# A change to a kernel

A Trainium2 kernel in Tile for eight cores. Each change is traced through the code before it is run; then its result is given, and at the end why.

## The kernel

This version passes the check below.

~~~python
import ml_dtypes
import numpy as np
from collections import deque
from contextlib import ExitStack
from concourse import bass, mybir
from concourse.libnrt import PhysicalAddress, logical_to_physical_core_id
from concourse.kernels.custom_comms.operand import get_peer_info
F32 = mybir.dt.float32
BF = mybir.dt.bfloat16
ALU = mybir.AluOpType
ACTF = mybir.ActivationFunctionType
AX = mybir.AxisListType
ET = mybir.EngineType
P = 128
SHIFT = 30.0
GROUPS = [list(range(8))]
def input_shard_spec():
    return {
        "x": (("core_a", "core_b"), "hbm", None),
        "ctx_768": (("core_a", "core_b"), "hbm", None),
    }
def _rope_tables():
    inv_freq = 1.0 / 10000.0 ** (np.arange(0, 32, 2, dtype=np.float32) / 32)
    t = np.arange(1024, dtype=np.float32)
    fr = np.einsum("i,j->ij", t, inv_freq).astype(np.float32)
    c, s = np.cos(fr), np.sin(fr)
    return np.ascontiguousarray(np.concatenate([c, c, -s, s], axis=-1).astype(ml_dtypes.bfloat16))
def _peer(arm, rank):
    base = arm.logical - arm.logical % 8
    phys = logical_to_physical_core_id(base + rank, arm.node_id_4)
    return get_peer_info(arm.pa, PhysicalAddress.from_phys(phys, node_id=arm.node_id_4))
def kernel(tc, ins, outs):
    nc = tc.nc
    out = outs[0]
    pid = nc.sync.partition_id()
    half = pid % 2
    x_d = ins["x"].rearrange("a t d -> (a t) d")
    ctx_d = ins["ctx_768"].rearrange("a t d -> (a t) d")
    rope = nc.inline_tensor(_rope_tables(), name="rope_tab")
    ident_d = nc.inline_tensor(np.eye(128).astype(ml_dtypes.bfloat16), name="ident_tab")
    with ExitStack() as es:
        sb = es.enter_context(tc.tile_pool(name="sb", bufs=1))
        wk2 = es.enter_context(tc.tile_pool(name="wk2", bufs=2))
        pP = es.enter_context(tc.tile_pool(name="pP", bufs=6))
        psS = es.enter_context(tc.psum_pool(name="psS", bufs=3))
        psA = es.enter_context(tc.psum_pool(name="psA", bufs=2))
        mhalf = sb.tile([P, 16], F32, name="mhalf")
        nc.gpsimd.memset(mhalf[:], -0.5)
        ident = sb.tile([P, P], BF, name="ident")
        gam = sb.tile([P, 4], F32, name="gam")
        bet = sb.tile([P, 4], F32, name="bet")
        nw = sb.tile([P, 4], F32, name="nw")
        bo = sb.tile([P, 512], BF, name="bo")
        x_sb = sb.tile([P, 4, 512], BF, name="x_sb")
        ctx_sb = sb.tile([P, 4, 384], BF, name="ctx_sb")
        wk_sb = sb.tile([P, 3, 1024], BF, name="wk_sb")
        wq_sb = sb.tile([P, 4, 1024], BF, name="wq_sb", tag="wq")
        wv_sb = sb.tile([P, 3, 1024], BF, name="wv_sb")
        wo_sb = sb.tile([P, 8, 512], BF, name="wo_sb")
        w1q_sb = sb.tile([P, 4, 512], BF, name="w1q_sb")
        w1kv_sb = sb.tile([P, 3, 1024], BF, name="w1kv_sb")
        w1o_sb = sb.tile([P, 4, 512], BF, name="w1o_sb")
        rtab = sb.tile([P, 4, 4, 16], BF, name="rtab")
        x_r = x_d[:, :].rearrange("(n p) d -> p n d", p=P)
        ctx_r = ctx_d[:, :].rearrange("(n p) d -> p n d", p=P)
        wk_r = ins["L0_xattn_Wk"].rearrange("(k p) n -> p k n", p=P)
        wq_r = ins["L0_xattn_Wq"].rearrange("(k p) n -> p k n", p=P)
        wv_r = ins["L0_xattn_Wv"].rearrange("(k p) n -> p k n", p=P)
        nc.sync.dma_start(x_sb[:, 0:2, :], x_r[:, 0:2, :])
        nc.scalar.dma_start(ident[:], ident_d[:, :])
        nc.scalar.dma_start(ctx_sb[:], ctx_r)
        with nc.allow_non_contiguous_dma(reason="small"):
            nc.gpsimd.dma_start(gam[:], ins["L0_xattn_gamma"].rearrange("(k p) -> p k", p=P))
            nc.gpsimd.dma_start(bet[:], ins["L0_xattn_beta"].rearrange("(k p) -> p k", p=P))
            nc.gpsimd.dma_start(nw[:], ins["L1_xattn_norm_w"].rearrange("(k p) -> p k", p=P))
        nc.sync.dma_start(wk_sb[:, :, 0:256], wk_r[:, :, 0:256])
        nc.scalar.dma_start(wq_sb[:, :, 0:256], wq_r[:, :, 0:256])
        nc.sync.dma_start(wv_sb[:, :, 0:512], wv_r[:, :, 0:512])
        nc.sync.dma_start(wk_sb[:, :, 256:1024], wk_r[:, :, 256:1024])
        nc.sync.dma_start(wq_sb[:, :, 256:1024], wq_r[:, :, 256:1024])
        nc.sync.dma_start(x_sb[:, 2:4, :], x_r[:, 2:4, :])
        nc.sync.dma_start(wv_sb[:, :, 512:1024], wv_r[:, :, 512:1024])
        nc.sync.dma_start(bo[:], ins["L0_xattn_bo"].rearrange("(o n) -> o n", o=1).broadcast_to([P, 512]))
        nc.sync.dma_start(rtab[:].rearrange("p n a b -> p n (a b)"),
                          rope[bass.ds(half * 512, 512), :].rearrange("(n p) c -> p n c", p=P))
        nc.sync.dma_start(w1kv_sb[:], ins["L1_xattn_wkv"].rearrange("(k p) n -> p k n", p=P))
        nc.sync.dma_start(wo_sb[:], ins["L0_xattn_Wo"].rearrange("(k p) n -> p k n", p=P))
        nc.sync.dma_start(w1q_sb[:], ins["L1_xattn_wq"].rearrange("(k p) n -> p k n", p=P))
        nc.sync.dma_start(w1o_sb[:], ins["L1_xattn_wout"].rearrange("(k p) n -> p k n", p=P))
        KN, VN = 4 * 512, 4 * 8 * 65
        ctxT = sb.tile([P, 3, 512], BF, name="ctxT")
        hT = sb.tile([P, 4, 512], BF, name="hT", tag="hT")
        KVo = [sb.tile([P, KN + VN], BF, name=f"KVo{g}") for g in range(2)]
        KVr = [sb.tile([P, KN + VN], BF, name=f"KVr{g}") for g in range(2)]
        QT = sb.tile([P, 8, 512], BF, name="QT")
        part = sb.tile([P, 8, 260], F32, name="part", tag="part")
        O = sb.tile([P, 4, 1024], BF, name="O", tag="O")
        OT = sb.tile([P, 8, 512], BF, name="OT", tag="OT")
        x1 = sb.tile([P, 4, 512], F32, name="x1")
        K1N, V1N = 4 * 512, 4 * 16 * 33
        KV1o = sb.tile([P, K1N + V1N], BF, name="KV1o")
        KV1r = sb.tile([P, K1N + V1N], BF, name="KV1r")
        Q1z = sb.tile([P, 4, 4, 2, 128], BF, name="Q1z")
        q1t = sb.tile([P, 4, 2, 512], BF, name="q1t")
        k1n = sb.tile([P, 4, 512], BF, name="k1n")
        D0 = sb.tile([P, 16, 4], F32, name="D0")
        D1 = sb.tile([P, 4, 16], F32, name="D1")
        def kt_ap(t, g, p4):
            return t[g][:, p4 * 512:(p4 + 1) * 512]
        def v_ap(t, g):
            return t[g][:, KN:KN + VN].rearrange("p (k h d) -> p k h d", k=4, d=65)
        def v1_ap(t):
            return t[:, K1N:K1N + V1N].rearrange("p (k h d) -> p k h d", k=4, d=33)
        for g in range(2):
            nc.vector.memset(v_ap(KVo, g)[:, :, :, 64:65], 1.0)
        nc.vector.memset(v1_ap(KV1o)[:, :, :, 32:33], 1.0)
        def ring(name, shape, dt):
            return psS.tile(shape, dt, name=name, tag="S")
        def ecopy(eng, dst, src):
            if eng == "a":
                nc.scalar.copy(dst, src)
            else:
                nc.vector.tensor_copy(dst, src)
        st = sb.tile([P, 4, 6], F32, name="st")
        mv = sb.tile([P, 4, 2], F32, name="mv")
        rstd = sb.tile([P, 4], F32, name="rstd")
        xh = sb.tile([P, 4, 512], BF, name="xh", tag="xh")
        def layernorm(b):
            for n in (2 * b, 2 * b + 1):
                nc.vector.bn_stats(st[:, n, :], x_sb[:, n, :])
                nc.vector.bn_aggr(mv[:, n, :], st[:, n, :])
            sl = slice(2 * b, 2 * b + 2)
            nc.vector.tensor_scalar(rstd[:, sl], mv[:, sl, 1], 1e-5, None, ALU.add)
            nc.gpsimd.tensor_tensor(rstd[:, sl], rstd[:, sl], mhalf[:, 0:2], ALU.pow)
            for n in (2 * b, 2 * b + 1):
                nc.vector.tensor_scalar(xh[:, n, :], x_sb[:, n, :], mv[:, n, 0:1], rstd[:, n:n + 1],
                                        ALU.subtract, ALU.mult)
        layernorm(0)
        def t_ctx():
            ps = ring("tp", [P, 2048], BF)
            for k in range(3):
                for n in range(4):
                    nc.tensor.transpose(ps[:, (k * 4 + n) * P:(k * 4 + n + 1) * P],
                                        ctx_sb[:, n, k * P:(k + 1) * P], ident[:])
            nc.scalar.copy(ctxT[:].rearrange("p k c -> p (k c)"), ps[:, 0:1536])
        def t_h(b, acts):
            ps = ring("tp", [P, 1024], BF)
            for k in range(4):
                for n in range(2):
                    nc.tensor.transpose(ps[:, (k * 2 + n) * P:(k * 2 + n + 1) * P],
                                        xh[:, 2 * b + n, k * P:(k + 1) * P], ident[:])
            for k in range(4):
                o, i = hT[:, k, b * 256:(b + 1) * 256], ps[:, k * 256:(k + 1) * 256]
                if k in acts:
                    nc.scalar.activation(o, i, ACTF.Identity, bias=bet[:, k:k + 1], scale=gam[:, k:k + 1])
                else:
                    nc.vector.tensor_scalar(o, i, gam[:, k:k + 1], bet[:, k:k + 1], ALU.mult, ALU.add)
        def q_proj(b, p0, np_, e):
            ps = ring("qp", [P, 4, 256], F32)
            for i in range(np_):
                p = p0 + i
                for k in range(4):
                    nc.tensor.matmul(ps[:, i, :], lhsT=wq_sb[:, k, p * P:(p + 1) * P],
                                     rhs=hT[:, k, b * 256:(b + 1) * 256], start=(k == 0), stop=(k == 3))
            ecopy(e, QT[:, p0:p0 + np_, b * 256:(b + 1) * 256], ps[:, 0:np_, :])
        def k_proj(p0, e):
            ps = ring("kp", [P, 2, 512], F32)
            for i in range(2):
                p = p0 + i
                for k in range(3):
                    nc.tensor.matmul(ps[:, i, :], lhsT=wk_sb[:, k, p * P:(p + 1) * P],
                                     rhs=ctxT[:, k, :], start=(k == 0), stop=(k == 2))
            o = (p0 % 4) * 512
            ecopy(e, KVo[p0 // 4][:, o:o + 1024], ps[:].rearrange("p a c -> p (a c)"))
        def v_proj(kt0, g, e):
            ps = ring("vp", [P, 2, 512], F32)
            for i in range(2):
                kt = kt0 + i
                for k in range(3):
                    nc.tensor.matmul(ps[:, i, :], lhsT=ctxT[:, k, kt * P:(kt + 1) * P],
                                     rhs=wv_sb[:, k, g * 512:(g + 1) * 512], start=(k == 0), stop=(k == 2))
            ecopy(e, v_ap(KVo, g)[:, kt0:kt0 + 2, :, 0:64], ps[:].rearrange("p a (h d) -> p a h d", d=64))
        def ot_tr(b):
            ps = ring("otp", [P, 8, 256], BF)
            for p in range(8):
                for n in range(2):
                    nc.tensor.transpose(ps[:, p, n * P:(n + 1) * P], O[:, 2 * b + n, p * P:(p + 1) * P], ident[:])
            nc.vector.tensor_copy(OT[:, :, b * 256:(b + 1) * 256], ps[:])
        rst = sb.tile([P, 4, 6], F32, name="rst")
        rmv = sb.tile([P, 4, 2], F32, name="rmv")
        rr = sb.tile([P, 4], F32, name="rr")
        xn = sb.tile([P, 4, 512], BF, name="xn", tag="xh")
        xnT = sb.tile([P, 4, 512], BF, name="xnT", tag="hT")
        def wo_proj(q):
            ps = ring("wo", [P, 512], F32)
            for p in range(8):
                nc.tensor.matmul(ps[:], lhsT=OT[:, p, q * P:(q + 1) * P], rhs=wo_sb[:, p, :],
                                 start=(p == 0), stop=(p == 7))
            nc.vector.scalar_tensor_tensor(x1[:, q, :], ps[:], 0.125, x1[:, q, :], ALU.mult, ALU.add)
            nc.vector.bn_stats(rst[:, q, :], x1[:, q, :])
            nc.vector.bn_aggr(rmv[:, q, :], rst[:, q, :])
            nc.vector.scalar_tensor_tensor(rr[:, q:q + 1], rmv[:, q, 0:1], rmv[:, q, 0:1], rmv[:, q, 1:2],
                                           ALU.mult, ALU.add)
            nc.vector.tensor_scalar(rr[:, q:q + 1], rr[:, q:q + 1], 1e-5, None, ALU.add)
            nc.gpsimd.tensor_tensor(rr[:, q:q + 1], rr[:, q:q + 1], mhalf[:, 0:1], ALU.pow)
            nc.vector.tensor_scalar(xn[:, q, :], x1[:, q, :], rr[:, q:q + 1], None, ALU.mult)
        def xn_tr(b):
            ps = ring("tp", [P, 1024], BF)
            for k in range(4):
                for n in range(2):
                    nc.tensor.transpose(ps[:, (k * 2 + n) * P:(k * 2 + n + 1) * P],
                                        xn[:, 2 * b + n, k * P:(k + 1) * P], ident[:])
            nc.vector.tensor_copy(xnT[:, :, b * 256:(b + 1) * 256], ps[:].rearrange("p (k c) -> p k c", k=4))
        def rope_norm(raw, tab, writes, qscale):
            t1 = wk2.tile([P, 512], BF, name="t1", tag="t1")
            t2 = wk2.tile([P, 512], BF, name="t2", tag="t2")
            ss = wk2.tile([P, 16], F32, name="ss", tag="ss")
            rn = wk2.tile([P, 16], F32, name="rn", tag="rn")
            rnb = wk2.tile([P, 16], BF, name="rnb", tag="rnb")
            r4 = raw[:].rearrange("p (h a d) -> p h a d", a=2, d=16)
            o4 = t2[:].rearrange("p (h a d) -> p h a d", a=2, d=16)
            cosb = tab[:, 0:2, :].rearrange("p a d -> p (a d)").unsqueeze(1).broadcast_to([P, 16, 32])
            nsb = tab[:, 2, :].unsqueeze(1).broadcast_to([P, 16, 16])
            psb = tab[:, 3, :].unsqueeze(1).broadcast_to([P, 16, 16])
            nc.vector.tensor_tensor(t1[:].rearrange("p (h d) -> p h d", d=32),
                                    raw[:].rearrange("p (h d) -> p h d", d=32), cosb, ALU.mult)
            nc.vector.tensor_tensor(o4[:, :, 0, :], r4[:, :, 1, :], nsb, ALU.mult)
            nc.vector.tensor_tensor(o4[:, :, 1, :], r4[:, :, 0, :], psb, ALU.mult)
            nc.vector.tensor_tensor(t1[:], t1[:], t2[:], ALU.add)
            nc.vector.tensor_tensor(t2[:], t1[:], t1[:], ALU.mult)
            nc.vector.tensor_reduce(ss[:], t2[:].rearrange("p (h d) -> p h d", d=32), AX.X, ALU.add)
            nc.vector.tensor_scalar(ss[:], ss[:], 1e-24, qscale, ALU.max, ALU.mult)
            nc.gpsimd.tensor_tensor(rn[:], ss[:], mhalf[:], ALU.pow)
            nc.vector.tensor_copy(rnb[:], rn[:])
            writes(t1, rnb)
        def kv1_proj(kt, e):
            ps = ring("k1p", [P, 2, 512], F32)
            for i in range(2):
                for k in range(3):
                    nc.tensor.matmul(ps[:, i, :], lhsT=ctxT[:, k, kt * P:(kt + 1) * P],
                                     rhs=w1kv_sb[:, k, i * 512:(i + 1) * 512], start=(k == 0), stop=(k == 2))
            def wr(t1, rnb):
                nc.vector.tensor_tensor(k1n[:, kt, :].rearrange("p (h d) -> p h d", d=32),
                                        t1[:].rearrange("p (h d) -> p h d", d=32),
                                        rnb[:].unsqueeze(2).broadcast_to([P, 16, 32]), ALU.mult)
            kv = wk2.tile([P, 512], BF, name="raw", tag="raw")
            nc.vector.tensor_copy(kv[:], ps[:, 0, :])
            ecopy(e, v1_ap(KV1o)[:, kt, :, 0:32], ps[:, 1, :].rearrange("p (h d) -> p h d", d=32))
            rope_norm(kv, rtab[:, kt], wr, 1.0)
        def k1_tr():
            ps = ring("k1t", [P, 2048], BF)
            for t in range(4):
                for j in range(4):
                    nc.tensor.transpose(ps[:, (t * 4 + j) * P:(t * 4 + j + 1) * P],
                                        k1n[:, j, t * P:(t + 1) * P], ident[:])
            nc.vector.tensor_copy(KV1o[:, 0:K1N], ps[:])
        def q1_proj(q):
            ps = ring("q1p", [P, 512], F32)
            for k in range(4):
                nc.tensor.matmul(ps[:], lhsT=xnT[:, k, q * P:(q + 1) * P], rhs=w1q_sb[:, k, :],
                                 start=(k == 0), stop=(k == 3))
            def wr(t1, rnb):
                for par in range(2):
                    nc.vector.tensor_tensor(
                        q1t[:, q, par, :].rearrange("p (h a d) -> p h a d", a=2, d=32)[:, :, par, :],
                        t1[:].rearrange("p (h a d) -> p h a d", a=2, d=32)[:, :, par, :],
                        rnb[:].rearrange("p (h a) -> p h a", a=2)[:, :, par].unsqueeze(2).broadcast_to([P, 8, 32]),
                        ALU.mult)
            raw = wk2.tile([P, 512], BF, name="raw", tag="raw")
            nc.vector.tensor_copy(raw[:], ps[:])
            rope_norm(raw, rtab[:, q], wr, 1.0 / 32.0)
        def q1_tr(q):
            ps = ring("q1tp", [P, 1024], BF)
            for i in range(8):
                t, par = i // 2, i % 2
                nc.tensor.transpose(ps[:, i * P:(i + 1) * P], q1t[:, q, par, t * P:(t + 1) * P], ident[:])
            nc.vector.tensor_copy(Q1z[:, q].rearrange("p t a c -> p (t a c)"), ps[:])
        O1 = sb.tile([P, 4, 512], BF, name="O1", tag="xh")
        O1T = sb.tile([P, 4, 512], BF, name="O1T", tag="hT")
        yb = sb.tile([P, 4, 512], BF, name="yb")
        evs = {}
        def o1_tr(q):
            ps = ring("o1t", [P, 512], BF)
            for k in range(4):
                nc.tensor.transpose(ps[:, k * P:(k + 1) * P], O1[:, q, k * P:(k + 1) * P], ident[:])
            nc.vector.tensor_copy(O1T[:, :, q * P:(q + 1) * P], ps[:].rearrange("p (k c) -> p k c", k=4))
        def w1o_proj(q):
            ps = ring("w1o", [P, 512], F32)
            for k in range(4):
                nc.tensor.matmul(ps[:], lhsT=O1T[:, k, q * P:(q + 1) * P], rhs=w1o_sb[:, k, :],
                                 start=(k == 0), stop=(k == 3))
            nc.vector.tensor_tensor(yb[:, q, :], ps[:], x1[:, q, :], ALU.add)
        o5 = out.rearrange("b (h n p) d -> (b h) n p d", h=2, p=P)
        def send_out(q):
            ev = sb.tile([P, 8, 512], BF, name=f"ev{q}", tag=("wq", "part", "OT", "O")[q])
            with tc.collective(replica_groups=GROUPS, shared_outs=[ev[:]], sems=1, stream=f"out{q}") as cc:
                inc = cc.remote_dma_broadcast_einops(ev[:], yb[:, q, :], remote_sem=cc.sems[0],
                                                     repeat="R p f -> S p R f")
                cc.wait_inc(cc.sems[0], inc, acquire=[ev[:]])
            nc.sync.dma_start(o5[:, q, :, :].rearrange("r p d -> p r d"), ev[:])
        def pair_send(pieces, name):
            with tc.collective(replica_groups=GROUPS, shared_outs=[d[:] for d, _ in pieces],
                               sems=len(pieces), stream=name) as cc:
                for arm in tc.SwitchCoreId([ET.Pool], n=128):
                    pr = _peer(arm, (arm.logical % 8) ^ 1)
                    for (d, s), sem in zip(pieces, cc.sems):
                        cc.remote_dma(d[:], s[:], remote_sem=sem, pid=pr.peer_pid, routing_id=pr.peer_routing_id,
                                      dma_engine_mask=pr.peer_dma_mask)
                        cc.wait_inc(sem, bin(pr.peer_dma_mask).count("1"), acquire=[d[:]])
        chunks = []
        for p in range(8):
            for kp in range(2):
                chunks.append(("A", 0, p, kp))
        for p in range(8):
            for kp in range(2, 4):
                chunks.append(("B", 0, p, kp))
        for p in range(8):
            for kp in range(4):
                chunks.append(("C", 1, p, kp))
        for q in range(4):
            for tp in range(2):
                for kt in range(8):
                    chunks.append(("D", q, tp, kt))
        n = len(chunks)
        st_S, st_P, acc = {}, {}, {}
        def src0(kt):
            return (KVo, kt) if kt < 4 else (KVr, kt - 4)
        def S(i):
            kind, b, u, kk = chunks[i]
            s = psS.tile([P, 2, 512], F32, name="S", tag="S")
            if kind != "D":
                for j in range(2):
                    T, kt = src0(2 * kk + j)
                    for h in range(2):
                        r = slice(64 * h, 64 * h + 64)
                        nc.tensor.matmul(s[:, h, j * 256:(j + 1) * 256],
                                         lhsT=kt_ap(T, u // 4, u % 4)[r, kt * P:(kt + 1) * P],
                                         rhs=QT[r, u, b * 256:(b + 1) * 256], start=True, stop=True,
                                         skip_group_check=True)
            else:
                T, kt = (KV1o, kk) if kk < 4 else (KV1r, kk - 4)
                for h in range(2):
                    r = slice(64 * h, 64 * h + 64)
                    for tt in range(2):
                        c = (2 * u + tt) * 512 + kt * P
                        nc.tensor.matmul(s[:, h, tt * 256:(tt + 1) * 256], lhsT=T[r, c:c + P],
                                         rhs=Q1z[r, b, 2 * u + tt].rearrange("p a c -> p (a c)"),
                                         start=True, stop=True, skip_group_check=True)
            st_S[i] = s
        def E(i):
            kind = chunks[i][0]
            pt = pP.tile([P, 2, 512], BF, name="Pt", tag="Pt")
            nc.scalar.activation(pt[:], st_S.pop(i)[:], ACTF.Exp, bias=(0.0 if kind == "D" else -SHIFT))
            st_P[i] = pt
        def A(i):
            kind, b, u, kk = chunks[i]
            pt = st_P.pop(i)
            if kind != "D":
                first, last = kk == (2 if kind == "B" else 0), kk == (1 if kind == "A" else 3)
                if first:
                    acc[0] = psA.tile([P, 512], F32, name="acc", tag="acc")
                a = acc[0]
                for j in range(2):
                    T, kt = src0(2 * kk + j)
                    for h in range(2):
                        for q in range(2):
                            o = (h * 2 + q) * 65
                            nc.tensor.matmul(a[:, o:o + 65],
                                             lhsT=pt[:, h, j * 256 + q * P:j * 256 + (q + 1) * P],
                                             rhs=v_ap(T, u // 4)[:, kt, 2 * (u % 4) + h, :],
                                             start=(first and j == 0 and h == 0 and q == 0),
                                             stop=(last and j == 1), skip_group_check=True)
                if last:
                    if kind == "A":
                        nc.vector.tensor_copy(part[:, u, :], a[:, 0:260])
                        return
                    tot = wk2.tile([P, 260], F32, name="tot", tag="tot")
                    if kind == "B":
                        nc.vector.tensor_tensor(tot[:], a[:, 0:260], part[:, u, :], ALU.add)
                    else:
                        nc.vector.tensor_copy(tot[:], a[:, 0:260])
                    tv = tot[:].rearrange("p (h q d) -> p h q d", h=2, d=65)
                    dsl = D0[:, 2 * u:2 * u + 2, 2 * b:2 * b + 2]
                    rc = wk2.tile([P, 2, 2], F32, name="rc", tag="rc")
                    nc.vector.tensor_copy(dsl, tv[:, :, :, 64])
                    nc.vector.reciprocal(rc[:], dsl)
                    nc.vector.tensor_tensor(
                        O[:, 2 * b:2 * b + 2, u * P:(u + 1) * P].rearrange("p q (h d) -> p h q d", h=2),
                        tv[:, :, :, 0:64], rc[:].unsqueeze(3).broadcast_to([P, 2, 2, 64]), ALU.mult)
            else:
                if kk == 0:
                    acc[0] = psA.tile([P, 512], F32, name="acc", tag="acc")
                a = acc[0]
                T, kt = (KV1o, kk) if kk < 4 else (KV1r, kk - 4)
                for i in range(8):
                    tt, h, par = i // 4, (i // 2) % 2, i % 2
                    c = tt * 256 + par * P
                    nc.tensor.matmul(a[:, i * 33:(i + 1) * 33], lhsT=pt[:, h, c:c + P],
                                     rhs=v1_ap(T)[:, kt, 8 * u + i, :],
                                     start=(kk == 0 and i == 0), stop=(kk == 7), skip_group_check=True)
                if kk == 7:
                    tot = wk2.tile([P, 264], F32, name="tot1", tag="tot1")
                    nc.vector.tensor_copy(tot[:], a[:, 0:264])
                    tv = tot[:].rearrange("p (h d) -> p h d", d=33)
                    dsl = D1[:, b, 8 * u:8 * u + 8]
                    rc = wk2.tile([P, 8], F32, name="rc1", tag="rc1")
                    nc.vector.tensor_copy(dsl, tv[:, :, 32])
                    nc.vector.reciprocal(rc[:], dsl)
                    nc.vector.tensor_tensor(
                        O1[:, b, u * 256:(u + 1) * 256].rearrange("p (h d) -> p h d", d=32),
                        tv[:, :, 0:32], rc[:].unsqueeze(2).broadcast_to([P, 8, 32]), ALU.mult)
        man = tc.manual_schedule(engines={ET.PE, ET.Activation})
        man.__enter__()
        def late_prep():
            nc.gpsimd.memset(q1t[:], 0.0)
            for n in range(4):
                nc.gpsimd.tensor_tensor(x1[:, n, :], x_sb[:, n, :], bo[:], ALU.add)
            for k in range(4):
                nc.gpsimd.tensor_scalar(w1q_sb[:, k, :], w1q_sb[:, k, :], nw[:, k:k + 1], 0.0, ALU.mult, ALU.add)
        t_ctx()
        k_proj(0, "a")
        t_h(0, (1, 3))
        q_proj(0, 0, 2, "v")
        tasks = deque()
        def add(d, fn, *a):
            tasks.append((d, lambda: fn(*a)))
        add(-1, v_proj, 0, 0, "v")
        add(-1, v_proj, 2, 0, "a")
        add(-1, k_proj, 2, "v")
        add(0, q_proj, 0, 2, 2, "a")
        add(0, lambda: layernorm(1))
        add(1, k_proj, 4, "v")
        add(1, late_prep)
        add(2, q_proj, 0, 4, 4, "a")
        add(2, v_proj, 0, 1, "v")
        add(3, v_proj, 2, 1, "a")
        add(3, k_proj, 6, "v")
        add(4.5, lambda: pair_send([(KVr[g], KVo[g]) for g in range(2)], "kv0"))
        add(6, t_h, 1, ())
        add(7, q_proj, 1, 0, 4, "a")
        add(8, q_proj, 1, 4, 4, "v")
        for kt in range(4):
            add(10 + 2 * kt, kv1_proj, kt, "v")
        add(18, k1_tr)
        add(18.6, lambda: pair_send([(KV1r, KV1o)], "kv1"))
        add(18, ot_tr, 0)
        add(20, wo_proj, 0)
        add(22, wo_proj, 1)
        add(24, xn_tr, 0)
        add(25, q1_proj, 0)
        add(26, q1_proj, 1)
        add(28, q1_tr, 0)
        add(29, q1_tr, 1)
        add(34, ot_tr, 1)
        add(35, wo_proj, 2)
        add(37, wo_proj, 3)
        add(39, xn_tr, 1)
        add(40, q1_proj, 2)
        add(41, q1_proj, 3)
        add(43, q1_tr, 2)
        add(44, q1_tr, 3)
        for q in range(3):
            add(42 + 8 * q, o1_tr, q)
            add(43 + 8 * q, w1o_proj, q)
            add(43 + 8 * q, send_out, q)
        for j in (0, 1):
            S(j)
            E(j)
        while tasks[0][0] < 0:
            tasks.popleft()[1]()
        nper = n // 2
        for m in range(nper):
            for j in (2 * m + 2, 2 * m + 3):
                if j < n:
                    S(j)
                    E(j)
            for j in (2 * m, 2 * m + 1):
                A(j)
            while tasks and tasks[0][0] <= m:
                tasks.popleft()[1]()
        while tasks:
            tasks.popleft()[1]()
        o1_tr(3)
        w1o_proj(3)
        send_out(3)
        man.__exit__(None, None, None)
~~~

## The check

Each version is built for the chip and then run in the instruction-level simulator with its race detector on. The run must end, and the outputs must be finite and agree with the reference within bounds. A version can fail by a data race, a semaphore race, a deadlock, NaN or inf, wrong values, a read of memory that it has not written, or a refusal by the build. The simulator fills memory that was never written with NaN and refuses most reads of bytes that still belong to an earlier tile. Tile gives a tile its slot at its first write; tiles of one tag take their slots in the order in which the code first writes them, while other ready work may be reordered; a deadlock over slots is found when the kernel is built. The race detector takes semaphore waits and drains, with what follows from them, as order. Queue order serves between TensorE's matmuls and transposes, except in the row-tile case below; on another engine it does not order a compute instruction's write after an earlier compute instruction's read, whatever the distance. It also counts as data races, when nothing orders them, two engines on one PSUM bank and 32-partition quadrant, reads included; two matmuls from different row tiles of one tiling mode into one bank and quadrant; and two Pool instructions in which different Q7 cores both read or both write the same 16 partitions, the cores being counted from each operand's start partition. A wait on an engine's compute instruction covers its earlier compute instructions. Most reads of SBUF or PSUM bytes last written under another tensor's name are refused, padding included.

## Change 1, to the kernel above

~~~diff
--- before.py
+++ after.py
@@ -47,8 +47,8 @@
         mhalf = sb.tile([P, 16], F32, name="mhalf")
         nc.gpsimd.memset(mhalf[:], -0.5)
         ident = sb.tile([P, P], BF, name="ident")
-        gam = sb.tile([P, 4], F32, name="gam")
-        bet = sb.tile([P, 4], F32, name="bet")
+        gb = sb.tile([P, 8], F32, name="gb")
+        gam, bet = gb[:, 0:4], gb[:, 4:8]
         nw = sb.tile([P, 4], F32, name="nw")
         bo = sb.tile([P, 512], BF, name="bo")
         x_sb = sb.tile([P, 4, 512], BF, name="x_sb")
@@ -66,13 +66,13 @@
         wk_r = ins["L0_xattn_Wk"].rearrange("(k p) n -> p k n", p=P)
         wq_r = ins["L0_xattn_Wq"].rearrange("(k p) n -> p k n", p=P)
         wv_r = ins["L0_xattn_Wv"].rearrange("(k p) n -> p k n", p=P)
+        small = sb.tile([P, 12], BF, name="small")
         nc.sync.dma_start(x_sb[:, 0:2, :], x_r[:, 0:2, :])
         nc.scalar.dma_start(ident[:], ident_d[:, :])
         nc.scalar.dma_start(ctx_sb[:], ctx_r)
         with nc.allow_non_contiguous_dma(reason="small"):
-            nc.gpsimd.dma_start(gam[:], ins["L0_xattn_gamma"].rearrange("(k p) -> p k", p=P))
-            nc.gpsimd.dma_start(bet[:], ins["L0_xattn_beta"].rearrange("(k p) -> p k", p=P))
-            nc.gpsimd.dma_start(nw[:], ins["L1_xattn_norm_w"].rearrange("(k p) -> p k", p=P))
+            nc.sync.dma_start(small[:, 0:4], ins["L0_xattn_gamma"].rearrange("(k p) -> p k", p=P))
+            nc.sync.dma_start(small[:, 4:8], ins["L0_xattn_beta"].rearrange("(k p) -> p k", p=P))
         nc.sync.dma_start(wk_sb[:, :, 0:256], wk_r[:, :, 0:256])
         nc.scalar.dma_start(wq_sb[:, :, 0:256], wq_r[:, :, 0:256])
         nc.sync.dma_start(wv_sb[:, :, 0:512], wv_r[:, :, 0:512])
@@ -80,6 +80,8 @@
         nc.sync.dma_start(wq_sb[:, :, 256:1024], wq_r[:, :, 256:1024])
         nc.sync.dma_start(x_sb[:, 2:4, :], x_r[:, 2:4, :])
         nc.sync.dma_start(wv_sb[:, :, 512:1024], wv_r[:, :, 512:1024])
+        with nc.allow_non_contiguous_dma(reason="small"):
+            nc.sync.dma_start(small[:, 8:12], ins["L1_xattn_norm_w"].rearrange("(k p) -> p k", p=P))
         nc.sync.dma_start(bo[:], ins["L0_xattn_bo"].rearrange("(o n) -> o n", o=1).broadcast_to([P, 512]))
         nc.sync.dma_start(rtab[:].rearrange("p n a b -> p n (a b)"),
                           rope[bass.ds(half * 512, 512), :].rearrange("(n p) c -> p n c", p=P))
@@ -102,7 +104,7 @@
         KV1r = sb.tile([P, K1N + V1N], BF, name="KV1r")
         Q1z = sb.tile([P, 4, 4, 2, 128], BF, name="Q1z")
         q1t = sb.tile([P, 4, 2, 512], BF, name="q1t")
-        k1n = sb.tile([P, 4, 512], BF, name="k1n")
+        k1n = sb.tile([P, 4, 512], BF, name="k1n", tag="k1n")
         D0 = sb.tile([P, 16, 4], F32, name="D0")
         D1 = sb.tile([P, 4, 16], F32, name="D1")
         def kt_ap(t, g, p4):
@@ -135,7 +137,10 @@
             for n in (2 * b, 2 * b + 1):
                 nc.vector.tensor_scalar(xh[:, n, :], x_sb[:, n, :], mv[:, n, 0:1], rstd[:, n:n + 1],
                                         ALU.subtract, ALU.mult)
+        man = tc.manual_schedule(engines={ET.PE, ET.Activation, ET.DVE, ET.Pool})
+        man.__enter__()
         layernorm(0)
+        nc.gpsimd.tensor_copy(gb[:], small[:, 0:8])
         def t_ctx():
             ps = ring("tp", [P, 2048], BF)
             for k in range(3):
@@ -211,11 +216,13 @@
                     nc.tensor.transpose(ps[:, (k * 2 + n) * P:(k * 2 + n + 1) * P],
                                         xn[:, 2 * b + n, k * P:(k + 1) * P], ident[:])
             nc.vector.tensor_copy(xnT[:, :, b * 256:(b + 1) * 256], ps[:].rearrange("p (k c) -> p k c", k=4))
+        later = deque()
+        def rope_fin():
+            later.popleft()()
         def rope_norm(raw, tab, writes, qscale):
             t1 = wk2.tile([P, 512], BF, name="t1", tag="t1")
             t2 = wk2.tile([P, 512], BF, name="t2", tag="t2")
             ss = wk2.tile([P, 16], F32, name="ss", tag="ss")
-            rn = wk2.tile([P, 16], F32, name="rn", tag="rn")
             rnb = wk2.tile([P, 16], BF, name="rnb", tag="rnb")
             r4 = raw[:].rearrange("p (h a d) -> p h a d", a=2, d=16)
             o4 = t2[:].rearrange("p (h a d) -> p h a d", a=2, d=16)
@@ -230,9 +237,8 @@
             nc.vector.tensor_tensor(t2[:], t1[:], t1[:], ALU.mult)
             nc.vector.tensor_reduce(ss[:], t2[:].rearrange("p (h d) -> p h d", d=32), AX.X, ALU.add)
             nc.vector.tensor_scalar(ss[:], ss[:], 1e-24, qscale, ALU.max, ALU.mult)
-            nc.gpsimd.tensor_tensor(rn[:], ss[:], mhalf[:], ALU.pow)
-            nc.vector.tensor_copy(rnb[:], rn[:])
-            writes(t1, rnb)
+            nc.gpsimd.tensor_tensor(rnb[:], ss[:], mhalf[:], ALU.pow)
+            later.append(lambda: writes(t1, rnb))
         def kv1_proj(kt, e):
             ps = ring("k1p", [P, 2, 512], F32)
             for i in range(2):
@@ -275,8 +281,8 @@
                 t, par = i // 2, i % 2
                 nc.tensor.transpose(ps[:, i * P:(i + 1) * P], q1t[:, q, par, t * P:(t + 1) * P], ident[:])
             nc.vector.tensor_copy(Q1z[:, q].rearrange("p t a c -> p (t a c)"), ps[:])
-        O1 = sb.tile([P, 4, 512], BF, name="O1", tag="xh")
-        O1T = sb.tile([P, 4, 512], BF, name="O1T", tag="hT")
+        O1 = sb.tile([P, 4, 512], BF, name="O1", tag="k1n")
+        O1T = sb.tile([P, 4, 512], BF, name="O1T")
         yb = sb.tile([P, 4, 512], BF, name="yb")
         evs = {}
         def o1_tr(q):
@@ -409,9 +415,8 @@
                     nc.vector.tensor_tensor(
                         O1[:, b, u * 256:(u + 1) * 256].rearrange("p (h d) -> p h d", d=32),
                         tv[:, :, 0:32], rc[:].unsqueeze(2).broadcast_to([P, 8, 32]), ALU.mult)
-        man = tc.manual_schedule(engines={ET.PE, ET.Activation})
-        man.__enter__()
         def late_prep():
+            nc.gpsimd.tensor_copy(nw[:], small[:, 8:12])
             nc.gpsimd.memset(q1t[:], 0.0)
             for n in range(4):
                 nc.gpsimd.tensor_tensor(x1[:, n, :], x_sb[:, n, :], bo[:], ALU.add)
@@ -441,28 +446,34 @@
         add(8, q_proj, 1, 4, 4, "v")
         for kt in range(4):
             add(10 + 2 * kt, kv1_proj, kt, "v")
-        add(18, k1_tr)
-        add(18.6, lambda: pair_send([(KV1r, KV1o)], "kv1"))
+            add(13 + 2 * kt, rope_fin)
         add(18, ot_tr, 0)
+        add(21, k1_tr)
+        add(21.6, lambda: pair_send([(KV1r, KV1o)], "kv1"))
         add(20, wo_proj, 0)
         add(22, wo_proj, 1)
         add(24, xn_tr, 0)
         add(25, q1_proj, 0)
         add(26, q1_proj, 1)
-        add(28, q1_tr, 0)
-        add(29, q1_tr, 1)
-        add(34, ot_tr, 1)
-        add(35, wo_proj, 2)
-        add(37, wo_proj, 3)
+        add(28, rope_fin)
+        add(29, rope_fin)
+        add(30, q1_tr, 0)
+        add(31, q1_tr, 1)
+        add(32, ot_tr, 1)
+        add(33, wo_proj, 2)
+        add(35, wo_proj, 3)
         add(39, xn_tr, 1)
         add(40, q1_proj, 2)
         add(41, q1_proj, 3)
-        add(43, q1_tr, 2)
-        add(44, q1_tr, 3)
+        add(43, rope_fin)
+        add(44, rope_fin)
+        add(45, q1_tr, 2)
+        add(46, q1_tr, 3)
         for q in range(3):
             add(42 + 8 * q, o1_tr, q)
             add(43 + 8 * q, w1o_proj, q)
             add(43 + 8 * q, send_out, q)
+        tasks = deque(sorted(tasks, key=lambda t: t[0]))
         for j in (0, 1):
             S(j)
             E(j)
~~~

### Trace

1. The diff, hunk by hunk.
 - `gam` and `bet` become views of one F32 tile `gb` [P,8].
 - A BF tile `small` [P,12] is added. Gamma and beta go into columns 0:8 and norm_w into 8:12, on `nc.sync` instead of `nc.gpsimd`.
 - `k1n` gets tag "k1n". `O1` moves from tag "xh" to "k1n", and `O1T` leaves "hT" for a slot of its own.
 - `manual_schedule` opens before `layernorm(0)` and now includes DVE and Pool. Pool copies `small[:, 0:8]` into `gb`, and `late_prep` copies `nw`.
 - `rope_norm` drops `rn`. Pool's pow writes BF `rnb`, and `writes` is deferred into the deque `later`.
 - Task keys move, `rope_fin` tasks appear, and the list is sorted by key.

2. Is the new DMA a cast on a hardware queue? The Trainium skill's DMA page lets only GpSimd-issued DMAs cast. The destination is BF. The passing code loads the sibling parameter with `nc.sync.dma_start(bo[:], ...)` into a BF tile, and x and all weights likewise, so those inputs are bf16 in DRAM. Gamma, beta and norm_w were on GpSimd with F32 destinations, which fits bf16 sources being cast there. Their dtype is not printed, so a small doubt stays, but everything visible points to bf16 and no cast. Descriptor count: 128 x 4 two-byte runs over 16 engines is 32 each, far below 65,535. Both uses sit inside `allow_non_contiguous_dma`.

3. Who writes `gb` and `nw` before they are read? `nc.gpsimd.tensor_copy(gb[:], small[:, 0:8])` follows both DMAs in program order and precedes `t_h(0, (1, 3))`, which reads `gam[:, k:k + 1]` and `bet[:, k:k + 1]`. Columns 0:4 and 4:8 match gamma and beta. `nw` is written at the top of `late_prep`, before the `w1q_sb` scaling reads it, and `small[:, 8:12]` was loaded before that. The copy is SBUF to SBUF, bf16 to F32, legal on Pool. Tile derives the semaphores from these accesses.

4. Does Pool's `nc.gpsimd.tensor_tensor(rnb[:], ss[:], mhalf[:], ALU.pow)` break anything? Operands are [P,16] in SBUF, output BF. The old route computed F32 and rounded through `tensor_copy`, so the value is rounded once either way. All Pool operands start at partition 0, so each Q7 core stays on its own 16 partitions.

5. Can the deferred `writes` deadlock on wk2, where t1 and rnb have two slots each? With DVE in program order this must be walked.
 - Key 10: proj kt0 (t1 slot 0). Key 12: proj kt1 (slot 1). Key 13: fin kt0 frees slot 0. Key 14: kt2 takes slot 0. Key 15: fin kt1 frees slot 1. Key 16: kt3 takes slot 1. Keys 17 and 19: fins kt2 and kt3.
 - Keys 25, 26: q 0 and 1. Keys 28, 29: their fins. Keys 40, 41: q 2 and 3. Keys 43, 44: fins.
 
 Never more than two are pending, and `popleft` matches production order. `raw`, `t2` and `ss` finish inside `rope_norm` or at the pow.

6. Does the sort keep producers ahead of consumers?
 - fin kt3 at 19, `k1_tr` at 21, and the send of KV1o at 21.6, which runs at m=22. The first D chunk is index 64, and S(64) is issued at m=31. KV1r is first read at S(68), m=33.
 - `ot_tr(0)` at 18: B chunks end at index 31, m=15. `ot_tr(1)` at 32: C ends at index 63, m=31, and tasks follow A within a trip.
 - wo_proj 20 and 22, `xn_tr(0)` 24, q1_proj 25 and 26, fins 28 and 29, q1_tr 30 and 31. S(64) reads Q1z[0] at m=31, after the task of m=30. S(80) at m=39 reads Q1z[1].
 - wo_proj 33 and 35, `xn_tr(1)` 39, q1_proj 40 and 41, fins 43 and 44, q1_tr 45 and 46. S(96) is at m=47 and S(112) at m=55. The margin for Q1z[2] is two trips.
 - o1_tr at 42, 50, 58: D groups end at m=39, 47, 55. At key 43 the stable sort gives `rope_fin`, `w1o_proj(0)`, `send_out(0)`.

7. Do the retagged bufs=1 slots hold under program order?
 - "k1n": k1n is last read by `k1_tr` at 21. O1 is first written after A(71), m=35. The release precedes it.
 - "xh": xh is last read by `t_h(1)` at 6 and xn is first written at 20. O1 on this tag would have been written at m=35 while `xn_tr(1)` at 39 still needed xn; the move removes that.
 - "hT": hT is last read at 8; xnT is written at 24.
 - ev0 on "wq" at 43 against the last read at 8; ev1 on "part" at 51 against m=15; ev2 on "OT" at 59 against `wo_proj(3)` at 35; ev3 on "O" at the end against 32.
 
 Every predecessor ends earlier in the written order.

8. PSUM: psS is 3 x 4 KiB, six banks, and psA is two, all eight, unchanged. Each `ring` tile is read out inside its own task, and each S tile by `E` straight after. pP holds at most four live tiles of six. No reuse waits on a later-written instruction, so in-order DVE closes no cycle with in-order PE.

9. Does in-order Pool hang across cores? `pair_send` runs in SwitchCoreId on Pool, with `cc.remote_dma` before `cc.wait_inc` for each piece. Peers run the same order, so both sends are issued before either wait needs them. Pool's work before the kv0 send (`layernorm`'s pows, `late_prep`) depends only on local DMAs and DVE. The pows for kt0 to kt3 come before the kv1 send in the order. How the builder treats the switch under a manual Pool is not shown.

10. Space: the growth is O1T's 4096 B. The sum: 51,520 to the end of the weight and input tiles, 512 rtab, 3072 ctxT, 4096 hT, 33,024 KVo/KVr, 8192 QT, 8320 part, 8192 O, 8192 OT, 8192 x1, 16,640 KV1, 8192 Q1z, 8192 q1t, 4096 k1n, 512 D0/D1, about 360 small tiles, 4096 each for xh, yb and O1T, wk2 about 10,624, pP 12,288. That is about 206,500 B against the roughly 208 KiB (212,992 B) usable per partition in the Trainium skill's SBUF page. Some 6 KB remain, enough for modest padding.

11. Weighing: no ordering fault, slot cycle or unwritten read appears. The riskiest new access is O1 in k1n's slot, closed by `add(21, k1_tr)` against the first O1 write at m=35. Next is the deferred `t1`/`rnb` pair, closed by `add(13 + 2 * kt, rope_fin)`. Residual doubts are the unprinted gamma dtype and Pool collectives under the manual schedule. The forecast is that the version will pass.

Verdict before the run: it passes the check (chance of passing: 77 in 100).

### Result

The version passed the check.

## Why change 1 passed

A near version deadlocked:

~~~text
concourse.bass_interp.DeadlockException: Deadlock detected!
Tile O1_188 (needed by I-2641, InstTensorTensor from kernel.py::415) is waiting for a slot of tag 'xh' of pool 'sb' (bufs=1); all of that tag's slots are held by xn_186.
If the tiles on a line above must be live at the same time, raise bufs= for their tag or give some of them another tag.
Core 0, ins I-2651, InstTensorScalarPtr from kernel.py::204 deadlocked waiting for instruction I-2641, InstTensorTensor from kernel.py::415 to start in instruction I-2651
Core 0, ins I-2652, InstBNStats from kernel.py::205 deadlocked waiting for instruction I-2651, InstTensorScalarPtr from kernel.py::204 to complete in instruction I-2652
[cut]
~~~

From that version to this one:

~~~diff
--- before.py
+++ after.py
@@ -105,5 +105,5 @@
         Q1z = sb.tile([P, 4, 4, 2, 128], BF, name="Q1z")
         q1t = sb.tile([P, 4, 2, 512], BF, name="q1t")
-        k1n = sb.tile([P, 4, 512], BF, name="k1n")
+        k1n = sb.tile([P, 4, 512], BF, name="k1n", tag="k1n")
         D0 = sb.tile([P, 16, 4], F32, name="D0")
         D1 = sb.tile([P, 4, 16], F32, name="D1")
@@ -282,6 +282,6 @@
                 nc.tensor.transpose(ps[:, i * P:(i + 1) * P], q1t[:, q, par, t * P:(t + 1) * P], ident[:])
             nc.vector.tensor_copy(Q1z[:, q].rearrange("p t a c -> p (t a c)"), ps[:])
-        O1 = sb.tile([P, 4, 512], BF, name="O1", tag="xh")
-        O1T = sb.tile([P, 4, 512], BF, name="O1T", tag="hT")
+        O1 = sb.tile([P, 4, 512], BF, name="O1", tag="k1n")
+        O1T = sb.tile([P, 4, 512], BF, name="O1T")
         yb = sb.tile([P, 4, 512], BF, name="yb")
         evs = {}
@@ -460,7 +460,7 @@
         add(30, q1_tr, 0)
         add(31, q1_tr, 1)
-        add(34, ot_tr, 1)
-        add(35, wo_proj, 2)
-        add(37, wo_proj, 3)
+        add(32, ot_tr, 1)
+        add(33, wo_proj, 2)
+        add(35, wo_proj, 3)
         add(39, xn_tr, 1)
         add(40, q1_proj, 2)
~~~

The riskiest place is the slot of `O1`. The change puts DVE under `manual_schedule`, so DVE runs in written order and a slot wait at the head of its queue blocks everything written behind it.

`O1` is first written by A(71), at m=35, ahead of that trip's tasks. In the near version `O1` had `tag="xh"`, held by `xn`. `xn` is released only after `xn_tr(1)`, key 39, which needs `wo_proj(3)`, run after A(71). So the write waits for work queued behind it on DVE. The message says this: O1_188, needed by I-2641, waits for the slot held by xn_186, and I-2651 waits for I-2641 to start. Counted from the diff's hunk headers, lines 204 and 205, where I-2651 and I-2652 come from, are the `x1` update and `bn_stats` of `wo_proj`.

`O1 = sb.tile([P, 4, 512], BF, name="O1", tag="k1n")` breaks the cycle. `k1n` is last read by `k1_tr`, key 21, fourteen trips earlier. The moved keys alone would not: `wo_proj(3)` at 35 and `xn_tr(1)` at 39 still follow A(71). That tiles of one tag share `bufs` slots is Tile's rule. The printed message shows the wait for the slot and the DVE work stuck behind it; the code supplies the link from the release of `xn` back to `wo_proj`.

The kernel before the change also had `O1` on "xh". There only PE and Activation were manual, so `wo_proj`'s DVE work could move ahead. `O1T` left "hT" as well, but the message names only 'xh'.

On a chip. No chip run of this version is shown, and a pass in the simulator leaves that open.

The trace in hindsight. The forecast was right. Step 7 decided it: it found that `O1` on "xh" would be written at m=35 while `xn_tr(1)` at 39 still needed `xn`, and saw the move remove that.

Step 9's "both sends are issued before either wait needs them" holds for the two peers' sends of one piece. As a claim about the two pieces of kv0 it gives the wrong order: the code writes `cc.wait_inc` for the first piece before the second `cc.remote_dma`. No hang follows either way: each piece's send is written before its own wait, and by default `wait_inc` only declares a count, executes nothing and holds no engine.

Step 10 is false in "The growth is O1T's 4096 B": `small` adds 24 B and dropping `rn` frees 128 B, so the net is 3992 B before padding. Its total of about 206,500 B recounts.

Step 2 guessed the unprinted parameter dtype, and step 9 left open Pool's switch under the manual schedule. The result settles that the build and simulator accept both.

To carry over. When a change adds an engine to a manual schedule, check every shared single-slot tag: of the previous tile's last reader, and all that reader needs, whatever runs on that engine must be written before the next tile's first write on that engine.
